# A change to a kernel

A Trainium2 kernel in Tile. Each change is traced through the code before it is run; then its result is given, and at the end why.

## The inputs

From the reference program:

~~~python
kernel_name = 'mk_adaln_ffn_d2_seqx_r4_0cfc04'
~~~

The reference program's inputs, by name, type and shape:

~~~text
x: float32 [128, 64, 512]
cond_2048: float32 [128, 512]
L0_cond_W_ih: float32 [512, 1536]
L0_cond_W_hh: float32 [512, 1536]
L0_cond_b_ih: float32 [1536]
L0_cond_b_hh: float32 [1536]
L0_ffn_weight: float32 [512, 512]
L0_ffn_bias: float32 [512]
L1_cond_b: float32 [512]
L1_ffn_gate_w: float32 [64, 512]
L1_ffn_w_gate: float32 [64, 512, 352]
L1_ffn_w_up: float32 [64, 512, 352]
L1_ffn_w_down: float32 [64, 352, 512]
L1_ffn_sw_gate: float32 [512, 704]
L1_ffn_sw_up: float32 [512, 704]
L1_ffn_sw_down: float32 [704, 512]
~~~

## The kernel

This version passes the check below. Parts that the changes do not touch are left out, as marked.

~~~python
from contextlib import ExitStack, nullcontext
import concourse.bass as bass
import concourse.tile as tile
from concourse import mybir
from concourse.masks import make_identity
from concourse._compat import with_exitstack
F32 = mybir.dt.float32
BF16 = mybir.dt.bfloat16
I32 = mybir.dt.int32
U8 = mybir.dt.uint8
F32R = mybir.dt.float32r
AF = mybir.ActivationFunctionType
ALU = mybir.AluOpType
AX = mybir.AxisListType
PSUM = bass.MemoryType.PSUM
DRAM = bass.MemoryType.DRAM
P = 128
B = 128
T = 64
D = 512
KD = D // P
NE = 64
TOPK = 6
CAP = 64
EI = 352
SI = 704
NT = B * T
NPAD = 64
TW = D + NE
DS = 16
NSL = D // 2 // DS
EPS = 1e-10
def expert_chunks():
    return [(c * P, min(P, EI - c * P)) for c in range((EI + P - 1) // P)]
@with_exitstack
def adaln_ffn_kernel(
    ctx: ExitStack,
    tc: tile.TileContext,
    x: bass.AP,
    xT: bass.AP,
    cond: bass.AP,
    taps: bass.AP,
    w_ih: bass.AP,
    w_hh: bass.AP,
    b_ih: bass.AP,
    b_hh: bass.AP,
    wfT: bass.AP,
    fbias: bass.AP,
# ... lines 49 to 57 left out
):
    nc = tc.nc
    dram = ctx.enter_context(tc.tile_pool(name="dram", bufs=1, space=DRAM))
    x1c = dram.tile([2 * NSL, T, B, DS], F32, name="x1c")
    tab = dram.tile([NT + NPAD, TW], F32, name="tab")
    tzd = dram.tile([2 * NSL, 2, T, DS, T // 2], F32, name="tzd")
    xts = dram.tile([T // 2, P, D], F32, name="xts")
    const = ctx.enter_context(tc.tile_pool(name="const", bufs=1))
    ident = const.tile([P, P], F32, name="ident")
    make_identity(nc, ident)
    before = const.tile([P, P], BF16, name="before")
    nc.gpsimd.memset(before, 1.0)
    nc.gpsimd.affine_select(
        out=before,
        in_=before,
        compare_op=ALU.is_gt,
        fill=0.0,
        base=0,
# ... lines 76 to 78 left out
    ci = const.tile([P, 1], I32, name="ci")
    nc.gpsimd.iota(ci, pattern=[[0, 1]], base=0, channel_multiplier=1)
    c2i = const.tile([P, CAP], I32, name="c2i")
    nc.gpsimd.iota(c2i, pattern=[[2, CAP]], base=0, channel_multiplier=0)
    def load_rows(dst, src):
        return nc.sync.dma_start(out=dst, in_=src.rearrange("(k p) n -> p k n", p=P))
    conv = ExitStack()
    tzs, xcs = [], []
    cb = conv.enter_context(
        tc.tile_pool(name="cb", bufs=1, side="right", reuse_waits="tile")
    ).tile([P, D], F32, name="cb")
    def conv_buffers(i):
        cv = conv.enter_context(
            tc.tile_pool(name=f"cv{i}", bufs=1, side="right", reuse_waits="tile")
        )
        tz = cv.tile([P, 2, 2, DS, T // 2], F32, name=f"tz{i}")
        tzs.append(tz)
        xcs.append(cv.tile([P, B, DS], F32, name=f"xc{i}"))
    def clear(i):
        nc.gpsimd.memset(tzs[i], 0.0)
    NCB = 4
# ... lines 100 to 103 left out
    HALVES = [(0, T // 2), (1, 0)]
    def toeplitz(q):
        for u, s0 in HALVES:
            i = nc.sync.dma_start(
                out=tzd[q, u, s0:],
                in_=bass.AP(
                    taps.tensor,
                    taps.offset + q * DS * 2 * T + s0 + u * T // 2,
                    [[1, T - s0], [2 * T, DS], [1, T // 2]],
                ),
            )
            tc.keep_in_program_order(i)
        nc.sync.dma_start(
            out=x1c[q, :TAIL].rearrange("s (r b) e -> (s r) (b e)", r=8), in_=zrow[: 8 * TAIL, : B * DS // 8]
        )
    def load_toeplitz(sl):
        for hf in range(2):
            for u, s0 in HALVES:
                (nc.sync if sl < NCB else nc.gpsimd).dma_start(
                    out=tzs[sl % NCB][2 * s0 + hf :: 2, hf, u], in_=tzd[2 * sl + hf, u, s0:]
                )
    def load_steps(sl, steps):
        for hf in range(2):
            nc.sync.dma_start(
                out=xcs[sl % NCB][2 * steps.start + hf : 2 * steps.stop : 2],
                in_=x1c[2 * sl + hf, steps],
            )
    TAIL = 2
    def load_piece(sl):
        load_toeplitz(sl)
        load_steps(sl, slice(0, T))
    LAST = 16
    grouped = []
    def conv_group(sl, g, ps):
        ps = ps.rearrange("p (j h t) -> p j h t", j=4, h=2)
        for j in range(4):
            for r in range(2):
                rows = slice(r * B // 2, (r + 1) * B // 2)
                i = nc.tensor.matmul(
                    ps[rows, j].rearrange("p h (u t) -> p h u t", u=2),
                    xcs[sl % NCB][:, rows, g * 4 + j],
                    tzs[sl % NCB][:, :, :, g * 4 + j, :],
                    start=True,
                    stop=True,
                )
        grouped.append(i)
        return ps
    HK = KD // 2
    HD = D // 2
    gis_ = ExitStack()
    ps_gi = gis_.enter_context(tc.tile_pool(name="ps_gi", bufs=1, space=PSUM))
    with (
        tc.tile_pool(name="io0", bufs=3) as io0,
        tc.tile_pool(name="xp", bufs=2) as xpp,
        tc.tile_pool(name="gi", bufs=9) as gip,
        tc.tile_pool(name="gt", bufs=2) as gtp,
        tc.tile_pool(name="el0", bufs=2) as el0,
        tc.tile_pool(name="w0", bufs=1) as w0,
        tc.tile_pool(name="ps_gh", bufs=1, space=PSUM) as ps_gh,
        tc.tile_pool(name="ps_f", bufs=1, space=PSUM) as ps_f,
    ):
        xps, xns = {}, {}
        def load_pair(t, queue=nc.gpsimd):
            xp = xpp.tile([P, 2, KD, B], F32, name="xp")
            queue.dma_start(out=xp, in_=xT[t : t + 2].rearrange("t p k b -> p t k b"))
            xps[t] = xp
        def load_x(t):
            xn = io0.tile([P, D], F32, name="xn")
            (nc.sync if t < 3 else nc.gpsimd).dma_start(out=xn, in_=x[:, t, :])
            xns[t] = xn
        xps[0] = xpp.tile([P, 2, KD, B], F32, name="xp")
        h = el0.tile([P, D], F32, name="h")
        whh = [w0.tile([P, KD, D], F32, name=f"whh{c}") for c in range(3)]
        sgn = w0.tile([P, KD, D], F32R, name="sgn")
        bhn = w0.tile([P, D], F32, name="bhn")
        fb = w0.tile([P, D], F32, name="fb")
        scale = w0.tile([P, 1], F32, name="scale")
        zrow = w0.tile([NPAD, TW], F32, name="zrow")
        ones = w0.tile([P, P], F32, name="ones")
        part = w0.tile([P, T], F32, name="part")
        total = w0.tile([P, 1], F32, name="total")
        half = w0.tile([P, 1], F32, name="half")
        nhalf = w0.tile([P, 1], F32, name="nhalf")
        wi_ = ExitStack()
        wi = wi_.enter_context(tc.tile_pool(name="wi", bufs=1))
        bi = wi.tile([P, 3 * D], F32, name="bi")
        wb = {
            (k, n): wi.tile([P, HK, HD], F32, name=f"w{k}{n}") for k in range(2) for n in range(2)
        }
        wih = {c: wi.tile([P, KD, D], F32, name=f"wih{c}") for c in (1, 2)}
        xc0 = xcs[0].rearrange("p b e -> p (b e)")
        cols = [slice(c * D, (c + 1) * D) for c in range(3)]
        def repeated(dst, row):
            nc.sync.dma_start(out=dst, in_=row.partition_broadcast(P))
        def load_block(k, n):
            load_rows(wb[k, n], w_ih[k * HD : (k + 1) * HD, n * HD : (n + 1) * HD])
        bh = {}
        def load_biases(c):
            repeated(bi[:, cols[c]], b_ih[cols[c]])
            if c != 2:
                bh[c] = el0.tile([P, D], F32, name="r")
                repeated(bh[c], b_hh[cols[c]])
        nc.sync.dma_start(out=xps[0][:, 0, :HK], in_=xT[0, :, :HK])
        load_block(0, 0)
        nc.sync.dma_start(out=xps[0][:, 1], in_=xT[1])
        load_block(0, 1)
        load_block(1, 1)
        load_biases(0)
        nc.sync.dma_start(out=xps[0][:, 0, HK:], in_=xT[0, :, HK:])
        load_block(1, 0)
        for c in (2, 1):
            load_rows(wih[c], w_ih[:, cols[c]])
            load_biases(c)
        nc.sync.dma_start(out=h, in_=cond)
        load_pair(2, nc.sync)
        for c in (0, 2, 1):
            load_rows(whh[c], w_hh[:, cols[c]])
            if c == 0:
                repeated(bhn, b_hh[cols[2]])
        repeated(fb, fbias)
        repeated(cb, cbias)
        nc.gpsimd.memset(zrow, 0.0)
        nc.sync.dma_start(out=tab[NT : NT + NPAD, :], in_=zrow)
        nc.sync.dma_start(out=out[NT : NT + NPAD, :], in_=zrow[:, :D])
        nc.vector.memset(ones, 1.0)
        ps = ps_f.tile([P, D], F32, name="psf")
        for _ in range(7):
            nc.tensor.matmul(ps[:, :P], ones, ones, start=True, stop=True)
        wsum = {}
        def prepare(c):
            if c == 0:
                w11, w12, w21, w22 = (wb[k, n] for k in range(2) for n in range(2))
            else:
                w = wih[c]
                w11, w12 = w[:, :HK, :HD], w[:, :HK, HD:]
                w21, w22 = w[:, HK:, :HD], w[:, HK:, HD:]
            t1, t2, t4 = (wi.tile([P, HK, HD], F32, name=f"t{n}{c}") for n in (1, 2, 4))
            todo = [
                (t1, w12, w11, ALU.subtract),
                (t2, w22, t1, ALU.subtract),
                (w12, w22, w12, ALU.subtract),
                (t4, w21, t2, ALU.subtract),
            ]
            if c in bh:
                b = bi[:, cols[c]]
                todo.insert(3, (b, b, bh[c], ALU.add))
            if c == 0:
                x1, x2, x7, x4 = xsums
                todo = [x1, todo[0], x2, todo[1], x7, *todo[2:4], x4, todo[4]]
            for operands in todo:
                with tc.issue_after(summed[-1].ins) if c == 0 and summed else nullcontext():
                    summed.append(nc.vector.tensor_tensor(*operands))
            wsum[c] = {1: w11, 2: w21, 3: w22, 4: t4, 5: t1, 6: t2, 7: w12}
        gis, last = {}, []
        made, summed, xsums = [], [], []
        def pair_operands(t):
            xp = xps.pop(t)
            x11, x12 = xp[:, 0, :HK], xp[:, 0, HK:]
            x21, x22 = xp[:, 1, :HK], xp[:, 1, HK:]
            s = xpp.tile([P, 3, HK, B], F32, name="xs")
            s1, s2, s4 = s[:, 0], s[:, 1], s[:, 2]
            todo = [
                (s1, x21, x22, ALU.add),
                (s2, s1, x11, ALU.subtract),
                (x21, x11, x21, ALU.subtract),
                (s4, x12, s2, ALU.subtract),
            ]
            if t == 0:
                xsums.extend(todo)
            else:
                for operands in todo:
                    nc.gpsimd.tensor_tensor(*operands)
            return {1: x11, 2: x12, 3: s4, 4: x22, 5: s1, 6: s2, 7: x21}
        class Chunk:
            def __init__(self, t, c, ops):
                self.c, self.ops, self.ws = c, ops, wsum[c]
                self.g = [gip.tile([P, 2, HD], F32, name="gi") for _ in range(2)]
                gis[t, c], gis[t + 1, c] = (g.rearrange("p h d -> p (h d)") for g in self.g)
                self.ps, self.p5 = {}, None
            def product(self, n):
                name, first = {
                    1: ("psx", True),
                    2: ("psx", False),
                    6: ("psy", True),
                    7: ("psw", True),
                    4: ("psw", False),
                    5: ("psz", True),
                    3: ("psz", False),
                }[n]
                if first:
                    self.ps[name] = ps_gi.tile([P, D], F32, name=name)[:, :HD]
                ps = self.ps[name]
                for k in range(HK):
                    i = nc.tensor.matmul(
                        ps,
                        self.ops[n][:, k, :],
                        self.ws[n][:, k, :],
                        start=(first and k == 0),
                        stop=(k == HK - 1),
                        skip_group_check=not first,
                    )
                made.append(i)
                g0, g1 = self.g
                add = nc.vector.tensor_add
                both = ps.unsqueeze(1).to_broadcast([P, 2, HD])
                b = bi[:, cols[self.c]].rearrange("p (h d) -> p h d", h=2)
                if n == 1:
                    self.p1 = gtp.tile([P, 2, HD], F32, name="p1")
                    add(self.p1, both, b)
                elif n == 6:
                    self.u2 = gtp.tile([P, 2, HD], F32, name="u2")
                    add(self.u2, both, self.p1)
                elif n == 7:
                    self.u3 = gtp.tile([P, HD], F32, name="u3")
                    add(self.u3, ps, self.u2[:, 1])
                    if self.p5 is not None:
                        add(g1[:, 1], self.p5, self.u3)
                elif n == 5 and "psw" not in self.ps:
                    self.p5 = ps
                elif n == 5:
                    add(g1[:, 1], ps, self.u3)
                elif n == 2:
                    add(g0[:, 0], ps, b[:, 0])
                elif n == 4:
                    add(g1[:, 0], ps, self.u2[:, 0])
                elif n == 3:
                    add(g0[:, 1], ps, self.u2[:, 1])
        def input_gates():
            prev = None
            for t in range(0, T, 2):
                ops = pair_operands(t)
                for c in (0, 2, 1):
                    if t == 0:
                        prepare(c)
                    cur = Chunk(t, c, ops)
                    for n in (1, 6, 7, 3, 2, 4, 5) if prev else (1, 5, 6, 7, 2, 4):
                        which = prev if n == 3 else cur
                        if which:
                            with tc.issue_after(made[-1].ins) if t == 0 and made else nullcontext():
                                which.product(n)
                            yield
                    prev = cur
            prev.product(3)
            yield
        def turned_up(src):
            ps = ps_f.tile([P, D], F32, name="psf").rearrange("p (k b) -> p k b", k=KD)
            for k in range(KD):
                nc.tensor.transpose(ps[:, k, :], src[:, k * P : (k + 1) * P], ident)
            return ps
        def transposed(src):
            ps = turned_up(src)
            hT = el0.tile([P, KD, B], F32, name="hT")
            nc.scalar.copy(hT, ps)
            return hT
        def parts(hT):
            hi = el0.tile([P, KD, B], F32R, name="hhi")
            nc.scalar.copy(hi, hT)
            lo = el0.tile([P, KD, B], F32R, name="hlo")
            nc.vector.tensor_sub(lo, hT, hi)
            return hi, lo
        def ffn(t, pieces):
            xn = xns.pop(t)
            nc.gpsimd.tensor_add(xn, xn, fb)
            ps = ps_f.tile([P, D], F32, name="psf")
            for i, piece in enumerate(pieces):
                for k in range(KD):
                    nc.tensor.matmul(
                        ps,
                        piece[:, k, :],
                        sgn[:, k, :],
                        start=(i == 0 and k == 0),
                        stop=(i == 1 and k == KD - 1),
                    )
            if t < T - TAIL:
                x1 = io0.tile([P, D], F32, name="x1")
            else:
                x1 = last[0][:, t - (T - TAIL)]
            nc.vector.scalar_tensor_tensor(x1, ps, scale, xn, ALU.mult, ALU.add)
            if t < T - TAIL:
                nc.sync.dma_start(
                    out=x1c[:, T - 1 - t, :, :].rearrange("q b e -> b q e"),
                    in_=x1.rearrange("b (q e) -> b q e", e=DS),
                )
            if t == T - 1 - TAIL:
                for sl in range(2):
                    load_steps(sl, slice(0, LAST))
                for sl in range(2, NCB):
                    load_piece(sl)
            (nc.gpsimd if t >= T - TAIL else nc.sync).dma_start(out=out_t[t], in_=x1)
            if t == T - 1 - LAST:
                for sl in range(2):
                    load_toeplitz(sl)
                    load_steps(sl, slice(LAST, T))
        stream = input_gates()
        load_x(0)
        for _ in range(24):
            next(stream)
        hT = transposed(h)
        wf = xc0[:, : KD * D].rearrange("p (k o) -> p k o", k=KD)
        load_rows(wf, wfT)
        wfl = wf.rearrange("p k o -> p (k o)")
        nc.vector.tensor_reduce(
            part, wfl.rearrange("p (a c) -> p a c", a=T), AX.X, ALU.add, apply_absolute_value=True
        )
        nc.vector.tensor_reduce(total, part, AX.X, ALU.add)
        ps_s = ps_f.tile([P, D], F32, name="psf")
        nc.tensor.matmul(ps_s[:, 0:1], ones, total, start=True, stop=True)
        nc.vector.tensor_scalar(scale, ps_s[:, 0:1], 1.0 / (D * D), None, ALU.mult)
        nc.vector.tensor_scalar(half, scale, EPS, 0.5, ALU.add, ALU.mult)
        nc.vector.tensor_scalar(nhalf, half, -1.0, None, ALU.mult)
        for k in range(KD):
            neg = el0.tile([P, D], F32, name="r")
            nc.vector.tensor_scalar(neg, wf[:, k, :], nhalf, None, ALU.is_lt)
            nc.vector.scalar_tensor_tensor(sgn[:, k, :], wf[:, k, :], half, neg, ALU.is_gt, ALU.subtract)
        for t in range(T):
            if t + 1 < T:
                load_x(t + 1)
            if t % 2 == 0 and 4 <= t + 4 < T:
                load_pair(t + 4)
            if t == 1:
                clear(0)
                clear(1)
            if 2 <= t < 2 * NSL + 2:
                toeplitz(t - 2)
            if t == T - TAIL:
# ... lines 429 to 432 left out
                tail = conv.enter_context(
                    tc.tile_pool(name="tail", bufs=1, side="right", reuse_waits="tile")
                )
                xl = tail.tile([P, TAIL, D], F32, name="xl")
                tap = tail.tile([P, TAIL, D], F32, name="tap")
# ... lines 438 to 441 left out
            for c in (0, 2, 1):
                ps = ps_gh.tile([P, D], F32, name=f"psgh{c}")
                for k in range(KD):
                    nc.tensor.matmul(
                        ps, hT[:, k, :], whh[c][:, k, :], start=(k == 0), stop=(k == KD - 1)
                    )
                ps_g.append(ps)
            ps_r, ps_n, ps_z = ps_g
            r = el0.tile([P, D], F32, name="r")
            nc.vector.tensor_add(r, ps_r, gis.pop((t, 0)))
            nc.scalar.activation(r, r, AF.Sigmoid)
            n = el0.tile([P, D], F32, name="n")
# ... lines 454 to 457 left out
            z = el0.tile([P, D], F32, name="z")
            nc.vector.tensor_add(z, ps_z, gis.pop((t, 1)))
            nc.scalar.activation(z, z, AF.Sigmoid)
            h_new = el0.tile([P, D], F32, name="h")
            nc.vector.tensor_sub(h_new, h, n)
            nc.vector.tensor_mul(h_new, h_new, z)
            nc.vector.tensor_add(h_new, h_new, n)
            if t > 0:
                ffn(t - 1, pieces)
            for _ in range(11 - t % 2):
                next(stream, None)
            h = h_new
            if t < T - 1:
                hT = transposed(h)
                pieces = parts(hT)
        early = [
            conv_group(0, g, ps_gi.tile([P, D], F32, name=f"ps{n}")) for g, n in enumerate("xyw")
        ]
        with tc.issue_after(grouped[-1].ins):
            turned = turned_up(h)
        early.append(conv_group(0, 3, ps_gi.tile([P, D], F32, name="psz")))
        pieces = parts(turned)
        with tc.issue_after(grouped[-1].ins):
            ffn(T - 1, pieces)
    TH = T // 2
    cum = ctx.enter_context(tc.tile_pool(name="cum", bufs=1)).tile([P, T, NE], U8, name="cum")
    first = ExitStack()
    hids = []
    for h_ in (1, 0):
        hids.insert(
            0,
            first.enter_context(tc.tile_pool(name=f"hid{h_}", bufs=1)).tile(
# ... lines 490 to 492 left out
    def hid(t):
        return hids[t // TH][:, t % TH, :]
    xl, tap = last
    def tail_products():
        nc.vector.tensor_mul(tap[:, 1], tap[:, 1], xl[:, 0])
        nc.vector.tensor_tensor(
            xl, xl, tap[:, 0].unsqueeze(1).to_broadcast([P, TAIL, D]), ALU.mult
        )
        nc.vector.tensor_add(xl[:, 1], xl[:, 1], tap[:, 1])
    copy = conv.enter_context(tc.tile_pool(name="copy", bufs=1)).tile([P, 4, 2 * DS], F32, name="copy")
    def store_first(d, rows=None):
        for t in range(4):
            nc.gpsimd.dma_start(
                out=tab_t[t, :, d], in_=hid(t)[:, d] if rows is None else rows[:, t]
            )
    cb_h = cb.rearrange("p (q h d) -> p q h d", h=2, d=DS)
    with tc.tile_pool(name="ps_c", bufs=4, space=PSUM) as ps_c:
        for sl in range(NSL):
# ... lines 511 to 515 left out
            for g in range(DS // 4):
                if early:
                    ps = early.pop(0)
                else:
                    ps = conv_group(sl, g, ps_c.tile([P, D], F32, name="psc"))
                d = slice(g * 4, g * 4 + 4)
                for th in range(2):
                    nc.vector.tensor_tensor(
# ... lines 524 to 526 left out
                        ps[:, :, :, th * TH : (th + 1) * TH].rearrange("p j h t -> p t h j"),
                        cb_h[:, sl, :, d].unsqueeze(1).to_broadcast([P, TH, 2, 4]),
                        ALU.add,
                    )
            if sl >= NCB:
                if sl == NCB:
                    tail_products()
                d = slice(0 if sl == NCB else 2 * DS * sl, 2 * DS * (sl + 1))
                nc.vector.tensor_add(
                    hids[1][:, TH - TAIL :, d], hids[1][:, TH - TAIL :, d], xl[:, :, d]
                )
            if sl == NSL - 1:
                nc.scalar.copy(copy, hids[0][:, :4, D - 2 * DS :])
                store_first(slice(D - 2 * DS, D), copy)
    conv.close()
    gis_.close()
    w1 = ctx.enter_context(tc.tile_pool(name="w1", bufs=1, side="right", reuse_waits="tile"))
    sh = ctx.enter_context(tc.tile_pool(name="sh", bufs=1, side="right"))
    shu = ctx.enter_context(tc.tile_pool(name="shu", bufs=2, side="right"))
    ps_gu = ctx.enter_context(tc.tile_pool(name="ps_gu", bufs=1, space=PSUM))
    ps_y = ctx.enter_context(tc.tile_pool(name="ps_y", bufs=2, space=PSUM))
    full = SI // P
    rest = SI - full * P
    swd = w1.tile([P, full, D], F32, name="swd")
    st4 = w1.tile([P, HK, full * P], F32, name="st4")
    st2 = w1.tile([P, HK, full * P], F32, name="st2")
    st1 = w1.tile([P, HK, full * P], F32, name="st1")
    gw = w1.tile([P, KD, NE], F32, name="gw")
    load_rows(gw, gateT)
    swr = w1.tile([P, KD, 2, rest], F32, name="swr")
    load_rows(swr[:, :, 0, :], sw_gate[:, full * P :])
    load_rows(swr[:, :, 1, :], sw_up[:, full * P :])
    swg = w1.tile([P, KD, full * P], F32, name="swg")
    load_rows(swg, sw_gate[:, : full * P])
    swu = w1.tile([P, KD, full * P], F32, name="swu")
    loaded = load_rows(swu, sw_up[:, : full * P])
    swdr = w1.tile([P, D], F32, name="swdr")
    sws = {1: swg[:, :HK], 2: swg[:, HK:], 3: swu[:, HK:], 4: st4, 5: st1, 6: st2, 7: swu[:, :HK]}
    def prepare_shared(c):
        w11, w12, w21, w22, t4, t1, t2 = (
            w[:, :, c * P : (c + 1) * P]
            for w in (sws[1], sws[7], sws[2], sws[3], st4, st1, st2)
        )
        nc.vector.tensor_sub(t1, w12, w11)
        nc.vector.tensor_sub(t2, w22, t1)
        nc.vector.tensor_sub(w12, w22, w12)
        return nc.vector.tensor_sub(t4, w21, t2)
    NB = 4
    marks = []
    products = []
    def behind(instructions, when=True):
        return tc.issue_after(instructions[-1].ins) if when and instructions else nullcontext()
    NI = T // NB
    QT = NB // 2 * P
    xrows = {}
    def rows_of(i):
        if i in xrows:
            return xrows[i]
        return hids[i * NB // TH][:, i * NB % TH : i * NB % TH + NB, :]
    def winograd(n, accs, lhs, rhs, k0=0):
        name = {1: "x", 2: "x", 6: "y", 7: "w", 4: "w", 5: "z", 3: "z"}[n]
        first = n in (1, 6, 7, 5)
        if first:
            accs[name] = (
                ps_y.tile([P, D], F32, name="y")
                if n == 6
                else ps_gu.tile([P, D], F32, name=f"ps{name}")
            )[:, :QT]
        ps = accs[name]
        for k in range(HK):
            r = rhs(k)
            i = nc.tensor.matmul(
                ps.rearrange("p (j b) -> p j b", b=P) if len(r.shape) == 3 else ps,
                lhs(k),
                r,
                start=(first and k == 0),
                stop=(k == HK - 1),
                skip_group_check=not first,
            )
        products.append(i)
        return ps
    add, mul = nc.vector.tensor_add, nc.vector.tensor_mul
    class Block:
        def __init__(self, c, ops, aT):
            self.c, self.ops, self.aT, self.accs = c, ops, aT[:, c], {}
        def product(self, n):
            ps = winograd(
                n,
                self.accs,
                lambda k: sws[n][:, k, self.c * P : (self.c + 1) * P],
                lambda k: self.ops[n][:, k],
            )
            one, two = self.aT[:, :QT], self.aT[:, QT:]
            if n == 1:
                self.u2 = shu.tile([P, QT], F32, name="u2")
                nc.scalar.copy(self.u2, ps)
            elif n == 6:
                add(self.u2, self.u2, ps)
            elif n == 7:
                self.u3 = sh.tile([P, QT], F32, name="u3")
                add(self.u3, ps, self.u2)
            elif n == 5:
                add(two, ps, self.u3)
                mul(two, two, self.g2)
            elif n == 2:
                self.g1 = sh.tile([P, QT], F32, name="g1")
                nc.scalar.activation(self.g1, ps, AF.Silu)
            elif n == 4:
                self.g2 = sh.tile([P, QT], F32, name="g2")
                add(self.g2, ps, self.u2)
                nc.scalar.activation(self.g2, self.g2, AF.Silu)
            elif n == 3:
                add(one, ps, self.u2)
                mul(one, one, self.g1)
    PLAIN = 2
    sds = {}
    def prepare_down():
        t = sh.tile([P, 3 * D], F32, name="space")
        t1, t2, t4 = (
            t[:, n * D : (n + 1) * D].rearrange("p (k d) -> p k d", k=HK) for n in range(3)
        )
        w11, w12 = swd[:, :HK, :HD], swd[:, :HK, HD:]
        w21, w22 = swd[:, HK : 2 * HK, :HD], swd[:, HK : 2 * HK, HD:]
        nc.vector.tensor_sub(t1, w12, w11)
        nc.vector.tensor_sub(t2, w22, t1)
        nc.vector.tensor_sub(w12, w22, w12)
        nc.vector.tensor_sub(t4, w21, t2)
        sds.update({1: w11, 2: w21, 3: w22, 4: t4, 5: t1, 6: t2, 7: w12})
    class Down:
        def __init__(self, p, aT, aTr, space):
            self.p, self.aT, self.aTr, self.accs = p, aT, aTr, {}
            self.steps = [slice(p * QT + j * P, p * QT + (j + 1) * P) for j in range(2)]
            s1, s2 = (
                space[:, (6 + n) * QT : (7 + n) * QT].rearrange("p (k b) -> p k b", k=HK)
                for n in range(2)
            )
            x11, x12 = (aT[:, h_ * HK : (h_ + 1) * HK, self.steps[0]] for h_ in range(2))
            x21, x22 = (aT[:, h_ * HK : (h_ + 1) * HK, self.steps[1]] for h_ in range(2))
            add(s1, x21, x22)
            nc.vector.tensor_sub(s2, s1, x11)
# ... lines 667 to 669 left out
        def last_sum(self):
            s4 = sh.tile([P, QT], F32, name="g1").rearrange("p (k b) -> p k b", k=HK)
            nc.vector.tensor_sub(s4, self.x12, self.ops[6])
            self.ops[3] = s4
        def product(self, n):
            ps = winograd(
                n, self.accs, lambda k: self.ops[n][:, k], lambda k: sds[n][:, k]
            )
            if n == 1:
                self.u2 = shu.tile([P, QT], F32, name="u2")
                nc.scalar.copy(self.u2, ps)
                add(self.u2, self.u2, self.accs["y"])
            elif n == 7:
                self.u3 = sh.tile([P, QT], F32, name="u3")
                add(self.u3, ps, self.u2)
            elif n == 5:
                self.v = sh.tile([P, QT], F32, name="g2")
                add(self.v, ps, self.u3)
        def block(self, name):
            if name == "v":
                self.accs["v"] = ps_y.tile([P, D], F32, name="y")[:, :QT]
            j, half_ = self.places[name]
            nc.tensor.matmul(
                self.accs[name],
                self.aT[:, full - 1, self.steps[j]],
                swd[:, full - 1, half_ * HD : (half_ + 1) * HD],
                start=(name == "v"),
                stop=False,
                skip_group_check=name != "v",
            )
        places = {"x": (0, 0), "v": (1, 1), "z": (0, 1), "w": (1, 0)}
        def finish(self, rows, sums):
            for name in ("x", "v", "z", "w"):
                j, half_ = self.places[name]
                part = slice(j * rest, (j + 1) * rest)
                nc.tensor.matmul(
                    self.accs[name],
                    self.aTr[part, self.p],
                    swdr[part, half_ * HD : (half_ + 1) * HD],
                    start=False,
                    stop=True,
                    skip_group_check=name != "v",
                )
            for name, more in (("x", None), ("v", self.v), ("z", self.u2), ("w", self.u2)):
                j, half_ = self.places[name]
                cols = slice(half_ * HD, (half_ + 1) * HD)
                dst = rows[:, 2 * self.p + j, cols]
                if sums is not None:
                    old = sums[:, 2 * self.p + j, cols]
                    if more is not None:
                        add(old, old, more)
                    add(old, self.accs[name], old)
                elif more is None:
                    nc.scalar.copy(dst, self.accs[name])
                else:
                    add(dst, self.accs[name], more)
    def sums_space(i):
        if i < PLAIN:
            return sh.tile([P, 3 * D], F32, name="space")
        if i < NI // 2:
            return rows_of(i - 2).rearrange("p j d -> p (j d)")
        return esp.tile([P, 4 * D], F32, name="es")
    def shared(i, sums=None):
        rows = rows_of(i).rearrange("p j (k b) -> p k j b", k=KD)
        x11, x12 = rows[:, :HK, :2], rows[:, HK:, :2]
        x21, x22 = rows[:, :HK, 2:], rows[:, HK:, 2:]
        space = sums_space(i)
        s = space[:, : 3 * D].rearrange("p (n k j b) -> p n k j b", n=3, k=HK, j=2)
        s1, s2, s4 = s[:, 0], s[:, 1], s[:, 2]
        with behind(marks, i == 0):
            nc.vector.tensor_add(s1, x21, x22)
        marks.append(nc.vector.tensor_sub(s2, s1, x11))
        if i == PLAIN:
            prepare_down()
        gu = ps_y.tile([P, D], F32, name="y")
        for k in range(KD):
            nc.tensor.matmul(
                gu.rearrange("p (j b) -> p j b", b=P),
                swr[:, k].rearrange("p w n -> p (w n)"),
# ... lines 749 to 752 left out
        aTr = sh.tile([P, 2, P], F32, name="aTr")
        for p in range(2):
            sg = sh.tile([P, QT], F32, name=f"g{p + 1}")
            nc.scalar.activation(sg[rest:], gu[:rest, p * QT : (p + 1) * QT], AF.Silu)
            with behind(marks, i == 0):
                for j in range(2):
                    nc.vector.tensor_mul(
# ... lines 760 to 767 left out
        aT = sh.tile([P, full, NB * P], F32, name="aT")
        prev = None
        for c in range(full):
            cur = Block(c, ops, aT)
            for n in (1, 6, 7, 3, 2, 4, 5):
                which = prev if n == 3 else cur
                if which:
                    with behind(products, i == 0 and c < 2):
                        which.product(n)
                    yield
# ... lines 778 to 784 left out
        if i < PLAIN:
            for p in range(2):
                ys = [
                    ps_y.tile([P, D], F32, name="y")
                    if p == 0
                    else ps_gu.tile([P, D], F32, name=f"ps{'wz'[j]}")
                    for j in range(2)
                ]
                for cs in (range(full - 1), range(full - 1, full)):
                    for j in range(2):
                        for c in cs:
                            nc.tensor.matmul(
                                ys[j],
                                aT[:, c, p * QT + j * P : p * QT + (j + 1) * P],
# ... lines 799 to 803 left out
                for j in range(2):
                    part = slice(j * rest, (j + 1) * rest)
                    nc.tensor.matmul(ys[j], aTr[part, p], swdr[part], start=False, stop=True)
                for j in range(2):
                    nc.scalar.copy(hid(i * NB + 2 * p + j), ys[j])
        else:
            for p in range(2):
                down = after
# ... lines 812 to 827 left out
                down.finish(rows_of(i), sums)
                if sums is not None:
                    for t in range(i * NB + 2 * p, i * NB + 2 * p + 2):
                        nc.sync.dma_start(out=out_t[t], in_=sums[:, t % NB])
                yield
    PIECES = 7 * full + 9
    def add_shared(i):
        for t in range(i * NB, i * NB + NB):
            nc.gpsimd.dma_start(out=out_t[t], in_=rows_of(i)[:, t % NB], accum_op=ALU.add)
    with (
        tc.tile_pool(name="sm", bufs=1) as sm,
        tc.tile_pool(name="ps_t1", bufs=2, space=PSUM) as ps_t1,
        tc.tile_pool(name="ps_l", bufs=1, space=PSUM) as ps_l,
    ):
        def turn(t):
            if t in (2, 3):
                ps = ps_y.tile([P, D], F32, name="y")
            else:
                ps = ps_t1.tile([P, D], F32, name="pst1")
            ps = ps.rearrange("p (k b) -> p k b", k=KD)
            for k in range(KD):
                last = nc.tensor.transpose(ps[:, k, :], hid(t)[:, k * P : (k + 1) * P], ident)
            return ps, last
        def route(i, turned={}):
            for j in range(NB):
                t = i * NB + j
                ps = turned[t] if t in turned else turn(t)[0]
                with behind(marks, t in turned):
                    copied = nc.vector.tensor_copy(hid(t).rearrange("p (k b) -> p k b", k=KD), ps)
                if t == NB - 1:
                    marks.append(copied)
                if t >= TH:
                    nc.sync.dma_start(out=xts[t - TH], in_=hid(t))
                yield
            lg = ps_l.tile([P, 2, P], F32, name="lg")
            for k in range(KD):
                for h_ in range(2):
                    nc.tensor.matmul(
                        lg[h_ * NE : (h_ + 1) * NE],
                        gw[:, k, :],
# ... lines 868 to 871 left out
            ls = sh.tile([P, QT], F32, name="g2").rearrange("p (j b) -> p j b", j=2)
            nc.scalar.copy(ls, lg)
            yield
            lgT = ps_l.tile([P, 2, P], F32, name="lg")
            for j in range(2):
                nc.tensor.transpose(lgT[:, j], ls[:, j, :], ident)
            lgT = lgT.rearrange("p j (h e) -> p (j h) e", h=2)
            nmax = sm.tile([P, NB], F32, name="nmax")
            nc.vector.tensor_reduce(nmax, lgT, AX.X, ALU.max)
            sc = sm.tile([P, NB, NE + 2], F32, name="sc")
            nc.gpsimd.memset(sc[:, :, NE:], -1.0)
            scn = sc[:, :, :NE]
            nc.vector.tensor_tensor(
                scn, lgT, nmax.unsqueeze(2).to_broadcast([P, NB, NE]), ALU.subtract
            )
            nc.scalar.activation(scn, scn, AF.Exp)
            ssum = sm.tile([P, NB], F32, name="ssum")
            nc.vector.tensor_reduce(ssum, scn, AX.X, ALU.add)
            nc.vector.reciprocal(ssum, ssum)
            nc.vector.tensor_tensor(
                scn, scn, ssum.unsqueeze(2).to_broadcast([P, NB, NE]), ALU.mult
            )
            yield
            top = sm.tile([P, NB, 8], F32, name="top")
            rep = sm.tile([P, NB, NE + 2], F32, name="rep")
            order = [(i * NB + j, 2 * (j % 2) + j // 2) for j in range(NB)]
            for t, r in order:
                nc.sync.dma_start(out=tab_t[t, :, D:], in_=sc[:, r, :NE])
                nc.vector.max(top[:, r], sc[:, r, :NE])
            nc.vector.memset(top[:, :, TOPK:], -1.0)
            for t, r in order:
                nc.vector.match_replace(rep[:, r], top[:, r], sc[:, r], -5.0)
                if t == 0:
                    nc.vector.tensor_scalar(cum[:, t, :], rep[:, r, :NE], -5.0, None, ALU.is_equal)
                else:
                    nc.vector.scalar_tensor_tensor(
                        cum[:, t, :], rep[:, r, :NE], -5.0, cum[:, t - 1, :], ALU.is_equal, ALU.add
                    )
            yield
        def put_rows(i):
            if i < NI:
                with tc.issue_after(loaded.ins):
                    for t in range(i * NB, i * NB + NB):
                        (nc.gpsimd if i == 1 else nc.sync).dma_start(
                            out=tab_t[t, :, :D], in_=hid(t)
                        )
# ... lines 918 to 935 left out
            def routing():
                if i == 0:
                    yield from ahead
                for r in (2 * i + 1, 2 * i + 2):
                    if r < NI:
                        yield from route(r, second if r == 1 else {})
# ... lines 942 to 952 left out
    slots = ctx.enter_context(tc.tile_pool(name="slots", bufs=1, reuse_waits="tile"))
    xrp = []
    def row_buffer(side):
        xrp.append(
            ctx.enter_context(
                tc.tile_pool(name=f"xr{len(xrp)}", bufs=1, side=side, reuse_waits="tile")
            )
        )
    def load_xrows(i):
        if i < NI:
            xrows[i] = xrp[i % 2].tile([P, NB, D], F32, name="xr")
            nc.sync.dma_start(
                out=xrows[i], in_=xts[i * NB - TH : (i + 1) * NB - TH].rearrange("t p d -> p t d")
            )
    row_buffer("left")
    load_xrows(NI // 2)
    esp = ctx.enter_context(tc.tile_pool(name="es", bufs=1, reuse_waits="tile"))
    wexs = []
    def expert_buffers(side):
        wexs.append(
            ctx.enter_context(
                tc.tile_pool(name=f"wex{len(wexs)}", bufs=1, side=side, reuse_waits="tile")
            )
        )
# ... lines 977 to 982 left out
    def load_gate_up(q):
        if q < NE // 2:
            for e in (2 * q, 2 * q + 1):
                wg = wexs[e % 4].tile([P, KD, EI], F32, name="wg")
                load_rows(wg, w_gate[e])
                wu = wexs[e % 4].tile([P, KD, EI], F32, name="wu")
                load_rows(wu, w_up[e])
                weights[e] = [wg, wu]
    def load_down(q):
        if q < NE // 2:
            for e in (2 * q, 2 * q + 1):
                wd = wexs[e % 4].tile([P, len(ech), D], F32, name="wd")
                load_rows(wd[:, :efull, :], w_down[e, : efull * P, :])
                nc.sync.dma_start(out=wd[:n_last, efull, :], in_=w_down[e, efull * P :, :])
                weights[e].append(wd)
# ... lines 998 to 1002 left out
    NPAIR = NE // 2
    QB = 7
    NB_ = (NPAIR + QB - 1) // QB
    W = T + 3
    idxp = slots.tile([P, NPAIR], I32, name="idxp")
    idxo = slots.tile([CAP, NPAIR], I32, name="idxo")
    with (
        tc.tile_pool(name="cnt", bufs=1, reuse_waits="tile") as cn,
        tc.tile_pool(name="oh", bufs=2, reuse_waits="tile") as ohp,
        tc.tile_pool(name="le", bufs=2, reuse_waits="tile") as lep,
        tc.tile_pool(name="ps_b", bufs=1, space=PSUM) as ps_bp,
        tc.tile_pool(name="ps_n", bufs=2, space=PSUM) as ps_n,
    ):
        def span(g):
            return g * QB, min(QB, NPAIR - g * QB)
        def count_slots():
            bf = cn.tile([P, 1], F32, name="bf")
            nc.vector.tensor_copy(bf, ci)
            cf = cn.tile([P, 1], F32, name="cf")
            nc.vector.tensor_copy(cf, bf)
            nc.vector.tensor_scalar(cf[CAP:], cf[CAP:], float(CAP), None, ALU.subtract)
            c2 = cn.tile([P, CAP], BF16, name="c2")
            nc.vector.tensor_copy(c2, c2i)
            nrow = cn.tile([P, NE], BF16, name="nrow")
            nc.vector.tensor_copy(nrow, cum[:, T - 1, :])
            ps_b = ps_bp.tile([P, NE], F32, name="psb")
            nc.tensor.matmul(ps_b, before, nrow, start=True, stop=True)
            carry = cn.tile([P, NE], BF16, name="carry")
            nc.vector.tensor_scalar(carry, ps_b, float(CAP + 1), None, ALU.min)
            shift = cn.tile([P, NE], F32, name="shift")
            nc.vector.scalar_tensor_tensor(shift, carry, -2.0, nrow, ALU.mult, ALU.subtract)
            shiftb = cn.tile([P, NE], BF16, name="shiftb")
            nc.vector.tensor_scalar(shiftb, shift, 1.0, None, ALU.add)
            pos = cn.tile([P, W, NE], BF16, name="pos")
# ... lines 1037 to 1043 left out
            cnt = cn.tile([P, NPAIR], F32, name="cnt")
            row = cn.tile([P, NPAIR], F32, name="row")
            one = cn.tile([P, NPAIR], F32, name="one")
            def mark(g):
# ... lines 1048 to 1050 left out
                far = ohp.tile([P, 2 * QB, CAP], BF16, name="far")
# ... lines 1052 to 1057 left out
                inrow = ohp.tile([P, 2 * QB, CAP], BF16, name="inrow")
# ... lines 1059 to 1068 left out
            for g in range(NB_):
                q0, nq = span(g)
                inrow = marks.pop(g)
                found = ps_n.tile([P, QB, W], F32, name="found")
# ... lines 1073 to 1081 left out
                thr = lep.tile([P, QB], F32, name="thr")
# ... lines 1083 to 1085 left out
                le = lep.tile([P, QB, T], F32, name="le")
# ... lines 1087 to 1099 left out
            past = cn.tile([P, 1], F32, name="past")
# ... lines 1101 to 1114 left out
    gat = ctx.enter_context(tc.tile_pool(name="gat", bufs=3, reuse_waits="tile"))
    ex = ctx.enter_context(tc.tile_pool(name="ex", bufs=2, reuse_waits="tile"))
    ps_e = ctx.enter_context(tc.tile_pool(name="ps_e", bufs=1, space=PSUM))
    def gather(q):
        rows = gat.tile([P, TW], F32, name="rows")
        nc.gpsimd.indirect_dma_start(
            out=rows,
            out_offset=None,
            in_=tab,
            in_offset=bass.IndirectOffsetOnAxis(ap=idxp[:, q : q + 1], axis=0),
        )
        return rows
    halves = [slice(j * CAP, (j + 1) * CAP) for j in range(2)]
    gathered = {0: gather(0), 1: gather(1)}
    class Pair:
        def __init__(self, q):
            self.q = q
        def inputs(self):
# ... lines 1133 to 1135 left out
            self.rw = ex.tile([P, 1], F32, name="rw")
# ... lines 1137 to 1140 left out
            ps = ps_e.tile([P, D], F32, name="py").rearrange("p (k b) -> p k b", k=KD)
            for k in range(KD):
                nc.tensor.transpose(ps[:, k, :], rows[:, k * P : (k + 1) * P], ident)
            self.xeT = ex.tile([P, KD, P], F32, name="xeT")
            nc.vector.tensor_copy(self.xeT, ps)
        def gate_up(self):
# ... lines 1147 to 1149 left out
            pg = ps_e.tile([P, EI], F32, name="pg")
            pu = ps_e.tile([P, EI], F32, name="pu")
# ... lines 1152 to 1161 left out
            self.a = a = ex.tile([P, EI], F32, name="a")
            nc.scalar.activation(a, pg, AF.Silu)
            nc.vector.scalar_tensor_tensor(a, a, self.rw, pu, ALU.mult, ALU.mult)
        def turn(self):
            load_gate_up(self.q + 2)
            ps = ps_e.tile([P, D], F32, name="py").rearrange("p (k b) -> p k b", k=KD)
            for c, (i0, n) in enumerate(ech):
                nc.tensor.transpose(ps[:n, c, :], self.a[:, i0 : i0 + n], ident)
            self.aeT = aeT = ex.tile([P, len(ech), P], F32, name="aeT")
            nc.vector.tensor_copy(aeT[:, :efull, :], ps[:, :efull, :])
            nc.vector.tensor_copy(aeT[:n_last, efull, :], ps[:n_last, efull, :])
        def down(self):
            q = self.q
            py = ps_e.tile([P, D], F32, name="py")
# ... lines 1176 to 1185 left out
            ys = ex.tile([P, D], F32, name="ys")
# ... lines 1187 to 1197 left out
    EPIECES = 3 * NPAIR + 1
# ... lines 1199 to 1215 left out
    SPREAD = 23
    slot = due = 0
    for i in range(NI // 2 + 1, NI):
        n = i - NI // 2 - 1
        sums = None
        if i == NI - 1:
            sums = xrp[(i + 1) % 2].tile([P, NB, D], F32, name="xr")
# ... lines 1223 to 1233 left out
def kernel(**inputs):
# ... lines 1235 to 1237 left out
    def arr(a):
        return np.ascontiguousarray(np.asarray(a))
# ... lines 1240 to 1243 left out
    ins = {
        "x": arr(x),
        "xT": arr(x.transpose(1, 2, 0).reshape(T, KD, P, B).transpose(0, 2, 1, 3)),
        "cond": arr(cond),
        "taps": taps,
        "w_ih": arr(inputs["L0_cond_W_ih"]),
# ... lines 1250 to 1265 left out
    for name, a in ins.items():
        arrays[f"in_{name}_dram"] = a
        args.append(
            nc.dram_tensor(
# ... lines 1270 to 1272 left out
    args.append(nc.dram_tensor("out_0_dram", (NT + NPAD, D), F32, kind="ExternalOutput").ap())
# ... lines 1274 to 1278 left out
~~~

## The check

Each version is built for the chip and then run in the instruction-level simulator with its race detector on. The run must end, and the outputs must be finite and agree with the reference within bounds. A version can fail by a data race, a semaphore race, a deadlock, NaN or inf, wrong values, a read of memory that it has not written, or a refusal by the build. The simulator fills memory that was never written with NaN and refuses most reads of bytes that still belong to an earlier tile. Tile gives a tile its slot at its first write; tiles of one tag take their slots in the order in which the code first writes them, while other ready work may be reordered; a deadlock over slots is found when the kernel is built.

## Change 1, to the kernel above

~~~diff
--- before.py
+++ after.py
@@ -200,16 +200,18 @@
         bh = {}
         def load_biases(c):
             repeated(bi[:, cols[c]], b_ih[cols[c]])
-            if c != 2:
+            if c == 1:
                 bh[c] = el0.tile([P, D], F32, name="r")
                 repeated(bh[c], b_hh[cols[c]])
-        nc.sync.dma_start(out=xps[0][:, 0, :HK], in_=xT[0, :, :HK])
+        brow = w0.tile([2, D], F32, name="brow")
+        nc.scalar.dma_start(out=xps[0][:, 0, :HK], in_=xT[0, :, :HK])
         load_block(0, 0)
-        nc.sync.dma_start(out=xps[0][:, 1], in_=xT[1])
+        for n, row in enumerate((b_ih, b_hh)):
+            nc.scalar.dma_start(out=brow[n : n + 1], in_=row[cols[0]].unsqueeze(0))
+        nc.scalar.dma_start(out=xps[0][:, 1], in_=xT[1])
         load_block(0, 1)
         load_block(1, 1)
-        load_biases(0)
-        nc.sync.dma_start(out=xps[0][:, 0, HK:], in_=xT[0, :, HK:])
+        nc.scalar.dma_start(out=xps[0][:, 0, HK:], in_=xT[0, :, HK:])
         load_block(1, 0)
         for c in (2, 1):
             load_rows(wih[c], w_ih[:, cols[c]])
@@ -246,14 +248,18 @@
             ]
             if c in bh:
                 b = bi[:, cols[c]]
-                todo.insert(3, (b, b, bh[c], ALU.add))
+                todo.append((b, b, bh[c], ALU.add))
             if c == 0:
                 x1, x2, x7, x4 = xsums
-                todo = [x1, todo[0], x2, todo[1], x7, *todo[2:4], x4, todo[4]]
+                todo = [x1, todo[0], x2, todo[1], x7, todo[2], x4, todo[3]]
             for operands in todo:
                 with tc.issue_after(summed[-1].ins) if c == 0 and summed else nullcontext():
                     summed.append(nc.vector.tensor_tensor(*operands))
             wsum[c] = {1: w11, 2: w21, 3: w22, 4: t4, 5: t1, 6: t2, 7: w12}
+        def first_biases():
+            ps = ps_f.tile([P, D], F32, name="psf")
+            made.append(nc.tensor.matmul(ps, ones[:2], brow, start=True, stop=True))
+            nc.scalar.copy(bi[:, cols[0]], ps)
         gis, last = {}, []
         made, summed, xsums = [], [], []
         def pair_operands(t):
@@ -341,6 +347,9 @@
                         if which:
                             with tc.issue_after(made[-1].ins) if t == 0 and made else nullcontext():
                                 which.product(n)
+                            if len(made) == 1:
+                                with tc.issue_after(made[-1].ins):
+                                    first_biases()
                             yield
                     prev = cur
             prev.product(3)
@@ -402,19 +411,20 @@
         wf = xc0[:, : KD * D].rearrange("p (k o) -> p k o", k=KD)
         load_rows(wf, wfT)
         wfl = wf.rearrange("p k o -> p (k o)")
-        nc.vector.tensor_reduce(
-            part, wfl.rearrange("p (a c) -> p a c", a=T), AX.X, ALU.add, apply_absolute_value=True
-        )
-        nc.vector.tensor_reduce(total, part, AX.X, ALU.add)
-        ps_s = ps_f.tile([P, D], F32, name="psf")
-        nc.tensor.matmul(ps_s[:, 0:1], ones, total, start=True, stop=True)
-        nc.vector.tensor_scalar(scale, ps_s[:, 0:1], 1.0 / (D * D), None, ALU.mult)
-        nc.vector.tensor_scalar(half, scale, EPS, 0.5, ALU.add, ALU.mult)
-        nc.vector.tensor_scalar(nhalf, half, -1.0, None, ALU.mult)
-        for k in range(KD):
-            neg = el0.tile([P, D], F32, name="r")
-            nc.vector.tensor_scalar(neg, wf[:, k, :], nhalf, None, ALU.is_lt)
-            nc.vector.scalar_tensor_tensor(sgn[:, k, :], wf[:, k, :], half, neg, ALU.is_gt, ALU.subtract)
+        def ternary():
+            nc.vector.tensor_reduce(
+                part, wfl.rearrange("p (a c) -> p a c", a=T), AX.X, ALU.add, apply_absolute_value=True
+            )
+            nc.vector.tensor_reduce(total, part, AX.X, ALU.add)
+            ps_s = ps_f.tile([P, D], F32, name="psf")
+            nc.tensor.matmul(ps_s[:, 0:1], ones, total, start=True, stop=True)
+            nc.vector.tensor_scalar(scale, ps_s[:, 0:1], 1.0 / (D * D), None, ALU.mult)
+            nc.vector.tensor_scalar(half, scale, EPS, 0.5, ALU.add, ALU.mult)
+            nc.vector.tensor_scalar(nhalf, half, -1.0, None, ALU.mult)
+            for k in range(KD):
+                neg = el0.tile([P, D], F32, name="r")
+                nc.vector.tensor_scalar(neg, wf[:, k, :], nhalf, None, ALU.is_lt)
+                nc.vector.scalar_tensor_tensor(sgn[:, k, :], wf[:, k, :], half, neg, ALU.is_gt, ALU.subtract)
         for t in range(T):
             if t + 1 < T:
                 load_x(t + 1)
@@ -464,6 +474,8 @@
             nc.vector.tensor_add(h_new, h_new, n)
             if t > 0:
                 ffn(t - 1, pieces)
+            else:
+                ternary()
             for _ in range(11 - t % 2):
                 next(stream, None)
             h = h_new
~~~

### Trace

1. Hunks in the diff's order.
 - `load_biases`: `if c == 1` replaces `if c != 2`, so only `bh[1]` is made (el0 tag "r"). `load_biases(0)` is removed.
 - New tile `brow` [2, D] in pool w0, filled by two scalar-queue DMAs. Three `xps[0]` loads move from the sync to the scalar queue.
 - `prepare`: the bias addition moves to the end of `todo`, and the c == 0 interleave is re-indexed.
 - New `first_biases`: a matmul into tag "psf" (ps_f, bufs=1), then a ScalarE copy to `bi[:, cols[0]]`.
 - `input_gates`: calls `first_biases()` when `len(made) == 1`.
 - The ternary block is wrapped in `ternary()` and called at t = 0, after `h_new`.

2. DMA changes. `brow[n : n + 1]` is [1, 512], and `row[cols[0]].unsqueeze(0)` is a 1-D slice of 512 given a leading 1, so the shapes agree. Row 0 is b_ih and row 1 is b_hh. The slices of `xps[0]` are unchanged: `[:, 0, :HK]`, `[:, 1]` and `[:, 0, HK:]` still cover both steps. ACT may issue hardware DMAs, according to the Trainium skill's DMA page; these are plain fp32 copies with no cast. Tile adds the waits on their completion. Nothing is wrong here.

3. Space. `brow` adds 2048 bytes per partition to w0. The sum at the start follows, taking two conv buffers as suggested by `clear(0)`, `clear(1)` and the later `load_piece(2..3)`; lines 100 to 103 are left out, as are 454 to 457.
 - const 1056; cb and two cv pairs 2048 + 32768 = 34816.
 - io0 12288; xp 14336; gi 18432; gt 10240; el0 with seven tags 28672.
 - w0: whh 24576, sgn 8192, bhn and fb 4096, zrow 2304, ones 512, part 256, four small tiles 128, brow 2048, giving 42112.
 - wi: bi 6144, wb 8192, wih 16384, nine t tiles 18432, giving 49152.
 - Total 211104, against about 208 KiB. It fits with about 1,700 bytes left, on that reading of the left-out lines.

4. `prepare` by hand. For c = 0, `bh` holds only key 1, so `todo` has four entries. The new list is x1, t1, x2, t2, x7, w12, x4, t4. `todo[3]` is `(t4, w21, t2, subtract)`, so every Winograd sum is still formed, and t2 reads the old `w22` and t1 before `w12` is overwritten. For c = 1 the entry `(b, b, bh[1], add)` comes fifth, still before `Chunk(0, 1)` reads `bi[:, cols[1]]`. For c = 2 nothing is added, as in the old code. The re-indexing is sound.

5. `first_biases` operands. `ones[:2]` is [2, 128] as lhsT, `brow` is [2, 512] as rhs, and the output is [128, 512] fp32, exactly one 2 KiB bank. Both operands start at partition 0, with K = 2. `ones` is written by `nc.vector.memset(ones, 1.0)` before the stream is first advanced. The result on each partition is b_ih + b_hh for columns 0 to 511, the value that the removed broadcasts and addition produced. `start=True` clears the bank's bits. ScalarE can read PSUM and write SBUF. The operation is legal and the value is right.

6. The "psf" order on one buffer: warm-up tile, `first_biases` tile, `transposed(h)`, then `ps_s` in `ternary`, then later steps. The warm-up needs no reader. Each later tile is read before the next is first written: the copy to `bi`, the copy to `hT`, the `tensor_scalar` for `scale`. The first write of each follows the code order, and no earlier reader depends on a later psf tile. There is no cycle through this slot.

7. Who writes `bi[:, cols[0]]` before its first read? With `load_biases(0)` gone, only `nc.scalar.copy(bi[:, cols[0]], ps)` in `first_biases` writes it. The loads for c = 2 and c = 1 write columns 1024 to 1535 and 512 to 1023. The readers are in `Chunk.product`, through `b = bi[:, cols[self.c]]`.
 First trip: t = 0, c = 0, `prev` is None, so n runs over (1, 5, 6, 7, 2, 4). For n = 1, `which.product(1)` is called with `made` empty. It emits two matmuls into psx, executes `made.append(i)`, and then, still inside that same call, reaches `if n == 1:` and traces `add(self.p1, both, b)`. That VectorE addition reads `bi[:, 0:512]`.
 Only after the call returns does `if len(made) == 1:` hold and `first_biases()` trace the writing copy.

8. Can scheduling rescue that order? Dependencies are taken from the access history as instructions are traced. The addition comes first and the copy second, so the edge between them is write-after-read: the copy waits for the addition, not the reverse. `issue_after(made[-1].ins)` adds only an edge behind the product's matmul on the same engine, and it does nothing to move the addition behind the copy. `bi` already has a slot from the c = 2 and c = 1 DMAs, but those never touch columns 0 to 511. The addition therefore reads bytes that no instruction has written, on every schedule. Pool wi is opened fresh above w0, and no earlier pool is seen closed there, so no older tile's data lies in those bytes.

9. Where the read goes. `p1` feeds `add(self.u2, both, self.p1)` at n = 6, then `u3` at n = 7, then `g1[:, 0]`, `g1[:, 1]` and `g0[:, 1]`. The result would be NaN in the r gate of steps 0 and 1, then in `h` and everything recurrent. Product 2, `add(g0[:, 0], ps, b[:, 0])`, comes after the copy and reads a proper bias. From t = 2 on, `bi[:, cols[0]]` is filled, so only the first chunk is hit.

10. `ternary` moved. Outside `ternary`, `sgn` and `scale` are first read by `ffn(0)` at t = 1, and `ternary()` runs at t = 0, so the writer still precedes the readers. `wf`, which lies in `xc0`, is read there; later fills of `xcs[0]` come at t near T and are held by write-after-read edges. In el0 tag "r" the first writes run bh[1], r of t = 0, then four `neg`. r is last read within step 0 before `ternary`, and `bh[1]` within `prepare(1)`. With two slots each frees in turn, so no cycle appears.

11. Weighing. Space, the matmul, the psf slot, the re-indexed list and the moved block all close. The certain fault is the vector addition of product 1 for chunk (0, 0), which reads `bi[:, 0:512]` one call before its only writer. The forecast is a failure through a read of never-written memory; NaN in later values (E) is the same fault seen downstream.

Verdict before the run: it reads memory that it has not written, or goes out of bounds (chance of passing: 4 in 100).

### Result

The version read memory that it had not written, or went out of bounds.

~~~text
RuntimeError: Attempt to read data for sbuf tensor bi_135 (id: 30) accessed memory that's uninitialized
~~~

## Trying a fix

Steps 7 and 8 found this fault. The tensor `bi` named in the message is the bias tile whose columns 0 to 511 `add(self.p1, both, b)` reads at t = 0, c = 0, n = 1, before `first_biases()` has been traced. The suffix 135 and id 30 are only labels of that tile.

~~~diff
--- before.py
+++ after.py
@@ -310,4 +310,7 @@
                     )
                 made.append(i)
+                if len(made) == 1:
+                    with tc.issue_after(made[-1].ins):
+                        first_biases()
                 g0, g1 = self.g
                 add = nc.vector.tensor_add
@@ -348,7 +351,4 @@
                             with tc.issue_after(made[-1].ins) if t == 0 and made else nullcontext():
                                 which.product(n)
-                            if len(made) == 1:
-                                with tc.issue_after(made[-1].ins):
-                                    first_biases()
                             yield
                     prev = cur
~~~

The bias matmul still follows the first product's matmuls, but the copy into `bi` is now traced before the first addition, which gains a read-after-write wait. That wait closes no cycle: the bias matmul needs `brow`, `ones` and the psf slot, none of which depends on `p1`. `made` then holds two entries, so the call happens once. Space and PSUM counts stay as before. The remaining risk is a fault hidden behind the early stop, perhaps around `ternary` or the tight SBUF total. Chance of passing: 90 in 100.

The patched version passed the check.

The run confirms that `bi` is written before its first read and that no further fault shows in the simulator; the patched version was not run on a chip. The patch cures the fault. It keeps the bias matmul behind the first product and gives up no part of the change; the first addition's wait for the copy is the missing data dependency. No other printed place needs the same repair. The small `brow` loads and the moved `ternary` were not tested alone.

## Why change 1 failed

Tile takes a data dependency from the order in which the code traces the accesses. A writer traced after a reader waits for it and supplies nothing, and `issue_after` orders only instructions on the engine of the named instruction.

In the earlier passing kernel the same addition was protected by `load_biases(0)` and the bias addition in `prepare(0)`, both traced earlier. The rule comes from the code and Tile's dependency tracking. A chip would add stale SBUF contents as the bias in the first r-gate chunk, so it would be harmed (not run).

The trace in hindsight. The forecast was right. Step 7 decided it, and step 8 closed the escape by reordering. The space sum recounts to 211104 of about 212,800 bytes, about 1,700 left. It rests on two conv buffers being open, inferred because lines 100 to 103 are left out. Step 10's claim that r is last read before `ternary` rests partly on left-out lines 454 to 457. The failing run shows that the build accepted the space and the slots. The patched version retains `brow`, the re-indexed list and the moved `ternary`, so those doubts close for the simulator. The NaN of step 9 would follow from the same read and is no second fault.

To carry over. When a tile's producer is moved from a load into code emitted beside its consumer, check that it is traced before the first read inside any helper called first; an ordering edge on another engine does not supply the missing data dependency.
